# A change to a kernel

A Trainium2 kernel in raw Bass. Each change is traced through the code before it is run; then its result is given, and at the end why.

## The inputs

From the reference program:

~~~python
kernel_name = 'mk_gnn_ffn_d4_gnn_r64_d198d8'
~~~

The reference program's inputs, by name, type and shape:

~~~text
x: float32 [128, 768]
src: int32 [4224]
dst: int32 [4224]
edge_weight: float32 [4224]
L0_gnn_W1: float32 [768, 6144]
L0_gnn_a_src1: float32 [8, 768]
L0_gnn_a_dst1: float32 [8, 768]
L0_gnn_b1: float32 [6144]
L0_gnn_W2: float32 [6144, 768]
L0_gnn_a_src2: float32 [1, 768]
L0_gnn_a_dst2: float32 [1, 768]
L0_gnn_b2: float32 [768]
L0_ffn_v_w: float32 [768]
L0_ffn_v_b: float32 []
L0_ffn_gate_w: float32 [768, 8]
L0_ffn_gate_b: float32 [8]
L0_ffn_w1: float32 [8, 768, 48]
L0_ffn_b1: float32 [8, 48]
L0_ffn_w2: float32 [8, 48, 768]
L0_ffn_b2: float32 [8, 768]
L0_ffn_out_w: float32 [2, 768]
L0_ffn_out_b: float32 [768]
L0_ffn_bk_scale: float32 [768]
L1_gnn_W: float32 [768, 768]
L1_gnn_b: float32 [768]
L1_ffn_Wg: float32 [768, 4]
L1_ffn_bg: float32 [4]
L1_ffn_Wge: float32 [4, 768, 8]
L1_ffn_bge: float32 [4, 8]
L1_ffn_W1: float32 [32, 768, 48]
L1_ffn_b1: float32 [32, 48]
L1_ffn_W2: float32 [32, 48, 768]
L1_ffn_b2: float32 [32, 768]
L2_gnn_Wd: float32 [768, 24]
L2_gnn_bd: float32 [24]
L2_gnn_Wu: float32 [24, 768]
L2_gnn_bu: float32 [768]
L2_gnn_W1: float32 [768, 256]
L2_gnn_b1: float32 [256]
L2_gnn_W2: float32 [256, 768]
L2_gnn_b2: float32 [768]
L2_ffn_w_in: float32 [64, 768]
L2_ffn_g_in: float32 [768]
L2_ffn_w_out: float32 [768, 32]
L2_ffn_g_out: float32 [32]
L3_gnn_W1: float32 [768, 768]
L3_gnn_b1: float32 [768]
L3_gnn_W2: float32 [768, 768]
L3_gnn_b2: float32 [768]
L3_ffn_wq: float32 [768, 768]
L3_ffn_bq: float32 [768]
L3_ffn_wk: float32 [768, 768]
L3_ffn_bk: float32 [768]
L3_ffn_wv: float32 [768, 768]
L3_ffn_bv: float32 [768]
L3_ffn_wo: float32 [768, 768]
L3_ffn_bo: float32 [768]
L3_ffn_ln1_g: float32 [768]
L3_ffn_ln1_b: float32 [768]
L3_ffn_ln2_g: float32 [768]
L3_ffn_ln2_b: float32 [768]
L3_ffn_fc1_w: float32 [48, 768]
L3_ffn_fc1_b: float32 [48]
L3_ffn_fc2_w: float32 [768, 48]
L3_ffn_fc2_b: float32 [768]
L3_ffn_r_ln_g: float32 [768]
L3_ffn_r_ln_b: float32 [768]
L3_ffn_r_in_w: float32 [512, 768]
L3_ffn_r_in_b: float32 [512]
L3_ffn_r_o1_w: float32 [512, 1024]
L3_ffn_r_o1_b: float32 [512]
L3_ffn_r_o2_w: float32 [256, 512]
L3_ffn_r_o2_b: float32 [256]
L3_ffn_r_o3_w: float32 [4, 256]
L3_ffn_r_o3_b: float32 [4]
L3_ffn_lra_down: float32 [3, 256, 768]
L3_ffn_lra_up: float32 [3, 768, 256]
~~~

## The kernel

This version passes the check below. Parts that the changes do not touch are left out, as marked.

~~~python
import concourse.bass as bass
from concourse import mybir
from contextlib import ExitStack
F32 = mybir.dt.float32
BF16 = mybir.dt.bfloat16
I32 = mybir.dt.int32
ALU = mybir.AluOpType
ACT = mybir.ActivationFunctionType
AX = mybir.AxisListType
P = 128
D = 768
C = D // P
# ... lines 13 to 17 left out
WIN = 512
# ... lines 19 to 30 left out
HID2 = 256
BIT = 32
RHD = 512
# ... lines 34 to 39 stand in the diff
for _name, _n in (("gat_b1", 48), ("bq", 6), ("bk", 6), ("ln1_g", 6), ("ln1_b", 6), ("r_ln_g", 6),
                  ("r_ln_b", 6), ("ln2_g", 6), ("ln2_b", 6), ("r_in_b", 4), ("r_o1_b", 4), ("r_o2_b", 2)):
    COLS[_name] = (_at, _at + _n)
# ... lines 43 to 46 left out
for _name, _n in (("l0_b1", H0), ("l2_b1", HID2), ("l0_gate", E0 + 1), ("l1_gate", G1N + G1N * E1N),
                  ("g_out", BIT), ("r_o3_b", 4)):
# ... lines 49 to 73 left out
 U_O, U_DOWN, U_UP) = range(len(UNITS))
def build(nc, a, out):
    ctx = ExitStack()
    with ctx:
        def sb(name, shape, dt=F32):
            return ctx.enter_context(nc.sbuf_tensor(name, shape, dt))
# ... lines 80 to 83 left out
        xb = sb("xb", [P, D])
        xn = sb("xn", [P, D])
        xT = sb("xT", [P, C, P])
        g1 = sb("g1", [P, D])
        g2 = sb("g2", [P, D])
        g3 = sb("g3", [P, D])
        g4 = sb("g4", [P, D])
        h1 = sb("h1", [P, 2 * D])
        h2 = sb("h2", [P, 2 * D])
        avec = sb("avec", [P, 2 * D])
        row0 = sb("row0", [P, D])
        row1 = sb("row1", [P, D])
# ... lines 96 to 102 left out
        att = sb("att", [P, 2, P])
# ... lines 104 to 109 left out
        rstd = sb("rstd", [P, 1])
        mhalf2 = sb("mhalf2", [P, 2])
        mhalf = mhalf2[:, 0:1]
        ones = sb("ones", [P, P])
# ... lines 114 to 119 left out
        desc = sb("desc", [P, E1N])
        comb = sb("comb", [P, 44])
        identb = sb("identb", [P, P], BF16)
# ... lines 123 to 129 stand in the diff
        ewb = sb("ewb", [P, 3, EC], BF16)
        ps = ctx.enter_context(nc.psum_tensor("ps", [P, 8 * WIN], F32))
        def bank(n, w=WIN, off=0, rows_=P):
            return ps[0:rows_, n * WIN + off:n * WIN + off + w]
        def head_psum(par):
            return ps[:, 0:D] if par == 0 else ps[:, WIN + 256:WIN + 256 + D]
        def score_ps(at):
            return ps[:, at * P:(at + 1) * P] if at < 10 else ps[:, (at + 2) * P:(at + 3) * P]
        def hat_at(c):
            return bank(4 + c // 2, P, c % 2 * P) if c < 5 else bank(7, P)
        ident = shiftm[:, P:2 * P]
# ... lines 141 to 153 left out
        S = {}
        def s(name):
            if name not in S:
                S[name] = sem(name)
            return S[name]
# ... lines 159 to 166 left out
        for u, parts in enumerate(UNITS):
            slot = (FIRST_SLOT + u) % SLOTS
# ... lines 169 to 175 stand in the diff
                if part == name:
                    v = ring[0:parts, slot, c0:c0 + n]
                    return v.rearrange(rearr, **kw) if rearr else v
            raise KeyError(name)
# ... lines 180 to 183 left out
        def cell(name, n=1):
            if name not in cell_at:
                cell_at[name] = sum(w for _, w in cell_at.values()), n
            lo, w = cell_at[name]
            assert w == n and lo + n <= 128
            return cells[:, lo:lo + n]
# ... lines 190 to 199 stand in the diff
            lo, hi = COLS[name]
            return cols[:, lo:hi] if i is None else cols[:, lo + i:lo + i + n]
# ... lines 202 to 218 left out
        def _(sp):
            def load_avec(h):
                wait(sp, "alpha_ready", h)
                sp.dma_start(avec[:], a["gat_a"][bass.ds(h, 1), :].broadcast_to([P, 2 * D])).then_inc(S["avec_in"], 16)
# ... lines 223 to 268 left out
            for n, (lo, hi) in enumerate(HALVES):
                sp.wait_ge(s("result_ready"), n + 1)
                sp.dma_start(out[:, lo:hi], xb[:, lo:hi]).then_inc(S["out_done"], 16)
            sp.wait_ge(S["out_done"], 32)
        @block.gpsimd
        def _(pool):
            def link(ins):
                chained(pool, "pool_step", ins)
            def inverse_root(k, root=rstd[:], of=var[:], half=mhalf):
                pool.wait_ge(s("var_ready"), k)
# ... lines 279 to 287 left out
            pool.tensor_copy(identb[:], ident).then_inc(s("constants"), 1)
            link(pool.iota(iotai, [[1, P]], base=0, channel_multiplier=0))
            pool.tensor_copy(iotab, iotai).then_inc(s("constants"), 1)
            pool.memset(ones[:], 1.0).then_inc(s("constants"), 1)
            pool.memset(zrow[:], 0.0).then_inc(s("constants"), 1)
            pool.memset(zT[:], 1.0).then_inc(s("constants"), 1)
# ... lines 294 to 302 left out
            def residual_bias(k, bias):
# ... lines 304 to 306 left out
                else:
                    pool.wait_ge(s("adj_scaled"), 1)
                pool.tensor_tensor(xb[:], x[:], bias, ALU.add).then_inc(s("xb_ready"), 1)
# ... lines 310 to 318 left out
            pool.tensor_tensor(xb[:], x[:], row0[:], ALU.add).then_inc(s("xb_ready"), 1)
# ... lines 320 to 344 left out
            pool.dma_start(g4[0:BIT, :], a["l2_wout"]).then_inc(s("in_wout"), 16)
            pool.wait_ge(S["xb_ready"], 2)
            load_row(row1[:], "l2_b2")
# ... lines 348 to 350 left out
            residual_bias(4, row1[:])
            pool.wait_ge(s("hid1_ready"), 4)
            load_row(avec[:, 0:D], "l3_b1")
            load_row(avec[:, D:2 * D], "bv")
            pool.wait_ge(S["xb_ready"], 3)
            load_row(row1[:], "l3_b2")
            inverse_root(6, twice)
            inverse_root(7)
# ... lines 359 to 365 stand in the diff
        @block.scalar
        def _(act):
            def copy(dst, src):
                return nc.scalar.activation(dst, src, ACT.Copy)
            def link(ins):
                chained(act, "act_step", ins)
            def part_T(k):
                for n in (0, 2):
                    act.wait_ge(s("T_ps"), 3 * k - 2 + n)
                    copy(xT[:, 2 * n:2 * n + 2, :], bank(4 + n, 2 * P).rearrange("p (c n) -> p c n", n=P)) \
# ... lines 376 to 383 left out
            def head_rows(h, par):
# ... lines 385 to 388 left out
                copy(h1[:, par * D:(par + 1) * D], head_psum(par)).then_inc(S["h_rows"], 1)
# ... lines 390 to 393 left out
            def head_attnT(h, par):
                wait(act, "attnT_ps", h + 1)
                copy(attnT[:, par, :], bank(7, P, 384)).then_inc(S["attnT_ready"], 1)
# ... lines 397 to 415 left out
            act.dma_start(row0[:], broadcast_row(a["gat_b2"], D)).then_inc(S["small_in"], 16)
            act.dma_start(row1[:], broadcast_row(a["l1_b"], D)).then_inc(S["small_in"], 16)
# ... lines 418 to 421 left out
            act.dma_start(bias1[0:MLP, 1:2], a["fc1_b"]).then_inc(S["small_in"], 16)
# ... lines 423 to 426 left out
            copy(h1[:, 0:WIN], bank(4)).then_inc(s("gat2_rows"), 1)
# ... lines 428 to 433 left out
            nc.scalar.activation(h1[:, 0:H0], h1[:, 0:H0], ACT.Gelu_apprx_tanh).then_inc(s("gelu0"), 1)
            act.wait_ge(s("hid0_ps"), 1)
            copy(h1[:, H0:2 * H0], ps[:, 4 * WIN:4 * WIN + H0]).then_inc(s("hid0T"), 1)
            act.wait_ge(s("l2_ps"), 1)
            copy(wuT, bank(6, C * (DOWN + 1))).then_inc(s("l2_copied"), 1)
            act.wait_ge(s("l2_ps"), 2)
            copy(up_first, bank(1, HID2, 0, DOWN + 1)).then_inc(s("l2_copied"), 1)
# ... lines 441 to 446 left out
            def hidden_gelu(g):
                act.wait_ge(s("hid1_ready"), g + 1)
                nc.scalar.activation(h1[:, g * H0:(g + 1) * H0], h1[:, g * H0:(g + 1) * H0], ACT.Gelu) \
                    .then_inc(s("gelu1"), 1)
            def hidden_T(g):
                act.wait_ge(s("hid1_ps"), g + 1)
                copy(h2[:, g * H0:(g + 1) * H0], bank(4 + g % 2, H0)).then_inc(s("hid1T"), 1)
# ... lines 454 to 458 left out
            hidden_gelu(3)
            hidden_T(2)
# ... lines 461 to 475 stand in the diff
            act.wait_ge(s("var_ready"), 6)
# ... lines 477 to 483 stand in the diff
                                     ACT.Copy, scale=-1.0).then_inc(s(signal), 1)
            act.wait_ge(s("bits_ps"), 1)
            copy(bitsT[:, 0:D // 2], bank(4, D // 4).bitcast(BF16)).then_inc(s("bitsT_ready"), 1)
# ... lines 487 to 500 stand in the diff
            act.wait_ge(s("mlp_ps"), 2)
            copy(fold_rows, bank(7, 2 * MLP, 2 * P)).then_inc(s("mlp_copied"), 1)
            for c in range(C):
# ... lines 504 to 519 stand in the diff
                    .then_inc(s("eT_ready"), 1)
            for f in range(4):
                act.wait_ge(s("ro1_ps"), f + 1)
                nc.scalar.activation(h1[:, 512 + f * P:512 + (f + 1) * P], bank(6 + f % 2, P), ACT.Gelu,
                                     bias=col("r_o1_b", f)).then_inc(s("h1T_ready"), 1)
            for f in range(2):
                act.wait_ge(s("ro2_ps"), f + 1)
                nc.scalar.activation(h1[:, 1024 + f * P:1024 + (f + 1) * P], bank(f % 2, P), ACT.Gelu,
                                     bias=col("r_o2_b", f)).then_inc(s("h2T_ready"), 1)
            for h in range(AH):
# ... lines 530 to 533 left out
                nc.scalar.activation(h1[:, h * P:(h + 1) * P], score_ps(h), ACT.Exp,
                                     bias=cell("s_negmax", AH)[:, h:h + 1], scale=AD ** -0.5,
                                     accum_out=cell("s_sum", AH)[:, h:h + 1]).then_inc(s("sexp"), 1)
            for g in range(3):
                act.wait_ge(s("pT_ps"), g + 1)
                copy(h2[:, g * 512:(g + 1) * 512], bank((4, 5, 3)[g])).then_inc(s("pT_ready"), 1)
            o_ps = ps[:, 0:AH * P].rearrange("p (c b n) -> p c b n", b=2, n=P)
            for n, (lo, hi) in enumerate(((0, 4), (4, C))):
                act.wait_ge(s("oT_ps"), n + 1)
                copy(xT[0:AD, lo:hi, :], o_ps[0:AD, lo:hi, 0, :]).then_inc(s("o_even_ready"), 1)
            nc.scalar.activation(cell("scrap"), mhalf[:], ACT.Gelu)
            for n in (0, 2):
                act.wait_ge(s("T_ps"), 22 + n)
# ... lines 547 to 555 stand in the diff
            def link(ins):
                chained(dve, "dve_step", ins)
            def statistics(n, src):
                lo, hi = HALVES[n]
# ... lines 560 to 563 left out
            def whiten(k):
                link(nc.vector.bn_aggr(mv[:], stats[:].rearrange("p a b -> p (a b)")))
                nc.vector.tensor_scalar(var[:], mv[:, 1:2], LN_EPS, None, ALU.add).then_inc(s("var_ready"), 1)
# ... lines 567 to 572 left out
            def centre(k):
                link(nc.vector.bn_aggr(mv[:], stats[:].rearrange("p a b -> p (a b)")))
                nc.vector.tensor_scalar(var[:], mv[:, 1:2], LN_EPS, None, ALU.add).then_inc(s("var_ready"), 1)
# ... lines 576 to 613 left out
            def head_softmax(h, par):
# ... lines 615 to 623 left out
                nc.vector.tensor_reduce(soft[:, 1:2], att[:, 1, :], AX.X, ALU.max, negate=True).then_inc(S["negmax"], 1)
# ... lines 625 to 630 left out
            def head_z(h):
# ... lines 632 to 634 left out
                nc.vector.tensor_tensor(g1[:].rearrange("p (c n) -> p c n", n=P),
                                        ps[:, 6 * WIN:6 * WIN + D].rearrange("p (c n) -> p c n", n=P),
                                        b1.unsqueeze(2).broadcast_to([P, C, P]), ALU.add).then_inc(S["z_ready"], 1)
# ... lines 638 to 676 left out
            def weigh_edges(n):
                for at in range(20 * n, min(20 * n + 20, 3 * EC)):
                    e, k = at // 3, at % 3
                    last_ = nc.vector.tensor_scalar(oh_src[:, 1 + k, e, :], iotab, idxb[:, 1, e:e + 1], ewb[:, k, e:e + 1],
                                                    ALU.is_equal, ALU.mult)
                last_.then_inc(s("ew_rows"), 1)
# ... lines 683 to 708 left out
            nc.vector.tensor_copy(h1[:, WIN:D], bank(5, D - WIN)).then_inc(S["h_rows"], 1)
# ... lines 710 to 716 left out
            def add_residual(k, at, base, worth_each=None):
                for n, (lo, hi) in enumerate(HALVES):
                    dve.wait_ge(s("rows_ps"), 2 * k - 1 + n)
                    part = ps[:, at + lo:at + hi]
# ... lines 721 to 812 left out
            scaled(h1[:, 0:H0], bank(0, H0), row("l0_b1")).then_inc(s("hid0_ready"), 1)
# ... lines 814 to 876 left out
            def hidden_bias(g):
                dve.wait_ge(s("hid1_mm"), g + 1)
                scaled(h1[:, g * H0:(g + 1) * H0], bank(g, H0), avec[:, g * H0:(g + 1) * H0]).then_inc(s("hid1_ready"), 1)
# ... lines 880 to 911 left out
            nc.vector.tensor_scalar(w_out_q, g1[0:BIT, :], -1.0, None, ALU.max).then_inc(s("w_quantised"), 1)
# ... lines 913 to 916 left out
            nc.vector.tensor_scalar(g1[0:BIT, :], w_out_q, w_mean, None, ALU.subtract).then_inc(s("w_quantised"), 1)
# ... lines 918 to 922 left out
            nc.vector.tensor_copy(g2[:, 0:HID2], bank(0, HID2)).then_inc(s("node_rows"), 1)
            dve.wait_ge(s("l2_ps"), 5)
            nc.vector.tensor_scalar(g1[:, 0:HID2], bank(1, HID2), 0.0, None, ALU.max).then_inc(s("node_rows"), 1)
# ... lines 926 to 929 left out
            nc.vector.tensor_scalar(var[:], mv[:, 1:2], 1.0 + RMS_EPS, RMS_EPS * LN_EPS, ALU.mult, ALU.add) \
                .then_inc(s("var_ready"), 1)
# ... lines 932 to 936 left out
            def integers(dst, tmp, root, n, parts):
# ... lines 938 to 949 left out
                for k, (lo, hi) in enumerate(cuts):
                    dve.wait_ge(S["dve_step"], used["dve_step"] - parts + k + 1)
                    nc.vector.tensor_scalar(dst[:, lo:hi], tmp[:, lo:hi], -128.0, None, ALU.max).then_inc(s("bits_ready"), 1)
            def quantise(k, dst, src, gain, n, tmp):
                link(nc.vector.tensor_tensor_reduce(tmp, src, src, 1.0, 0.0, ALU.mult, ALU.add, square))
                nc.vector.tensor_scalar(var[:], square, 1.0 / n, RMS_EPS, ALU.mult, ALU.add).then_inc(s("var_ready"), 1)
# ... lines 956 to 963 left out
            dve.wait_ge(s("bits_ps"), 2)
            nc.vector.tensor_copy(bitsT[:, D // 2:D], bank(5, D // 4).bitcast(BF16)).then_inc(s("bitsT_ready"), 1)
            worth_of(0, cell("unit_in"))
            dve.wait_ge(s("bit_ps"), 1)
            nc.vector.tensor_scalar(g1[:, 0:2 * BIT], bank(6, 2 * BIT), cell("unit_in"), None, ALU.mult).then_inc(s("gated"), 1)
            expd, y = g1[:, 2 * BIT:3 * BIT], g1[:, 3 * BIT:4 * BIT]
            dve.wait_ge(s("gated"), 1)
            link(nc.vector.tensor_tensor(y, g1[:, 0:BIT], g1[:, BIT:2 * BIT], ALU.mult))
# ... lines 972 to 974 left out
            link(nc.vector.tensor_tensor(y, y, expd, ALU.mult))
            bits_y = h2[:, 0:BIT // 2].bitcast(BF16)
# ... lines 977 to 991 stand in the diff
            link(nc.vector.bn_aggr(mv[:], stats[:].rearrange("p a b -> p (a b)")))
            nc.vector.tensor_scalar(both_var[:, 1:2], mv[:, 1:2], 1.0 + LN_EPS, LN_EPS * LN_EPS, ALU.mult, ALU.add) \
                .then_inc(s("var_ready"), 1)
            nc.vector.tensor_scalar(both_var[:, 0:1], mv[:, 1:2], LN_EPS, None, ALU.add).then_inc(s("var_ready"), 1)
# ... lines 996 to 999 left out
            affine_T("zhatT_ps", xT[:].rearrange("p c n -> p (c n)"), "r_ln", "xrT_ready")
            affine_T("zhatT_ps", g1, "ln1", "xaT_ready")
            link(nc.vector.tensor_scalar(xn[:], x[:], mv[:, 0:1], both_root[:, 0:1], ALU.subtract, ALU.mult))
# ... lines 1003 to 1015 left out
            lg, bit, nbit, sel = cell("router_logits", 4), cell("bits", 2), cell("not_bits", 2), cell("selected", 3)
# ... lines 1017 to 1022 left out
            nc.vector.tensor_tensor(sel[:, 2:3], bit[:, 0:1], nbit[:, 1:2], ALU.mult).then_inc(s("router_done"), 1)
# ... lines 1024 to 1040 left out
            nc.vector.tensor_tensor(g4[:], ps[:, 6 * WIN:6 * WIN + D], avec[:, D:2 * D], ALU.add).then_inc(s("v_ready"), 1)
# ... lines 1042 to 1045 left out
            for n, (lo, hi) in enumerate(((0, 4), (4, C))):
                dve.wait_ge(s("oT_ps"), n + 1)
                nc.vector.tensor_copy(xT[AD:P, lo:hi, :], o_ps[AD:P, lo:hi, 1, :]).then_inc(s("o_odd_ready"), 1)
            for n, (lo, hi) in enumerate(HALVES):
                dve.wait_ge(s("wo_ps"), n + 1)
                nc.vector.scalar_tensor_tensor(out=g1[:, lo:hi], in0=ps[:, 4 * WIN + lo:4 * WIN + hi],
                                               scalar=bit[:, 0:1], in1=g3[:, lo:hi], op0=ALU.mult, op1=ALU.add) \
# ... lines 1053 to 1056 left out
            nc.vector.tensor_scalar(var[:], mv[:, 1:2], LN_EPS, None, ALU.add).then_inc(s("var_ready"), 1)
            dve.wait_ge(s("T_ps"), 23)
            nc.vector.tensor_copy(xT[:, 2:4, :], bank(7, 2 * P).rearrange("p (c n) -> p c n", n=P)) \
                .then_inc(s("T_inner_ready"), 1)
            shift = cell("mean_share")
            dve.wait_ge(s("rstd_ready"), 10)
            link(nc.vector.tensor_scalar(shift, mv[:, 0:1], rstd[:], -1.0, ALU.mult, ALU.mult))
# ... lines 1064 to 1087 stand in the diff
                    .then_inc(s("result_ready"), 1)
        @block.tensor
        def _(pe):
            mm, tr = nc.tensor.matmul, nc.tensor.transpose
            def stay_warm(n, spare=7):
                some = shiftm[:].bitcast(BF16)
                for _ in range(n):
                    mm(bank(spare), some[:, 0:P], some[:, 0:WIN], start=True, stop=True)
            def warm_until(n, name, value):
                stay_warm(n)
                pe.wait_ge(s(name), value)
            def T_at(c):
                return bank(4 + c // 2, P, c % 2 * P)
            def transpose_rows(src, name, before):
                for c in range(C):
                    if c in before:
                        pe.wait_ge(s(name), before[c])
                    last = tr(T_at(c), src[:, c * P:(c + 1) * P], ident)
                    if c % 2:
                        last.then_inc(s("T_ps"), 1)
# ... lines 1108 to 1114 left out
            def transpose_hats(src, name, signal):
                for c in range(C):
                    if c % 3 == 0:
                        pe.wait_ge(s(name), 1 + c // 3)
                    last = tr(hat_at(c), src[:, c * P:(c + 1) * P], ident)
# ... lines 1120 to 1123 left out
            def wait_T(k, c):
                if c in (0, 4):
                    pe.wait_ge(s("T_outer_ready"), 2 * k - 1 + c // 4)
# ... lines 1127 to 1136 stand in the diff
                wait_unit(pe, u)
                w = unit(u, name, "p (c n) -> p c n", c=C)
                for lo, hi in HALVES:
                    if between is not None and lo > 0:
                        between()
                    for c in range(C):
                        if lo == 0:
                            wait_T(k, c)
                        last = mm(ps[:, at + lo:at + hi], xT[:, c, :], w[:, c, lo:hi], start=(c == 0), stop=(c == C - 1))
                    last.then_inc(s(signal), 1)
            def head_product(n, par, in_value, after_first=None, halfway=None):
# ... lines 1148 to 1151 left out
                at = 0 if par == 0 else WIN + 256
# ... lines 1153 to 1169 left out
            def turn_attention(h):
                wait(pe, "attn_ready", h + 1)
                wait(pe, "attnT_ready", h)
                tr(bank(7, P, 384), att[:, 1, :], ident).then_inc(S["attnT_ps"], 1)
# ... lines 1174 to 1195 left out
            def turn_adjacency(n, adjT):
                pe.wait_ge(s("adj_half"), n + 1)
                tr(bank(3, P), adjT[:], ident).then_inc(s("adj_ps"), 1)
# ... lines 1199 to 1252 left out
            for lo, hi in HALVES:
                mm(ps[:, lo:hi], attnT[:, 0, :], h1[:, lo:hi], start=True, stop=True).then_inc(s("rows_ps"), 1)
# ... lines 1255 to 1301 left out
            tr(bank(7, P, 0, 11), comb[:, 0:11], ident).then_inc(s("combT_ps"), 1)
            pe.wait_ge(s("combT_ready"), 1)
            pe.wait_ge(s("tail_ready"), 1)
            for lo, hi in HALVES:
                mm(ps[:, 2 * WIN + lo:2 * WIN + hi], combT[0:11, :], g3[0:11, lo:hi], start=False, stop=True) \
                    .then_inc(s("rows_ps"), 1)
# ... lines 1308 to 1326 left out
            def hidden(g):
# ... lines 1328 to 1331 left out
                for c in range(C):
                    last_ = mm(bank(g, H0), xT[:, c, :], weights[:, c, lo:lo + H0], start=(c == 0), stop=(c == C - 1))
                last_.then_inc(s("hid1_mm"), 1)
            def turn_hidden(g):
# ... lines 1336 to 1338 left out
                for c in range(3):
                    last_ = tr(bank(4 + g % 2, P, c * P), h1[:, g * H0 + c * P:g * H0 + (c + 1) * P], ident)
                last_.then_inc(s("hid1_ps"), 1)
            def hidden_out(g):
# ... lines 1343 to 1346 left out
                for lo, hi in HALVES:
                    for c in range(3):
                        last_ = mm(ps[:, lo:hi], h2[:, g * H0 + c * P:g * H0 + (c + 1) * P],
                                   weights[:, 3 * (g % 2) + c, lo:hi], start=False, stop=(g == 3 and c == 2))
                    if g == 3:
                        last_.then_inc(s("rows_ps"), 1)
# ... lines 1353 to 1356 left out
            tr(bank(7, P, 0, 32), comb[:, 0:32], ident).then_inc(s("combT_ps"), 1)
# ... lines 1358 to 1363 left out
            for lo, hi in HALVES:
# ... lines 1365 to 1369 left out
            mm(bank(7, 1, P), ones[:], cell("w_abs", 2)[:, 0:1], start=True, stop=True)
            mm(bank(7, 1, P + 1), ones[0:BIT, :], cell("w_abs", 2)[0:BIT, 1:2], start=True, stop=True) \
# ... lines 1372 to 1375 left out
            pe.wait_ge(s("w_quantised"), 3)
            for c in range(C):
# ... lines 1378 to 1392 stand in the diff
            for c in range(C):
                wait_T(5, c)
                last = mm(bank(7, P, 0, DOWN), w[:, c, :], xT[:, c, :], start=(c == 0), stop=(c == C - 1))
            last.then_inc(s("l2_ps"), 1)
            w = unit(U_L2, "l2_w1", "p (c n) -> p c n", c=C)
            for c in range(C):
                mm(bank(0, HID2), xT[:, c, :], w[:, c, :], start=(c == 0), stop=False)
            pe.wait_ge(s("l2_copied"), 3)
            mm(bank(0, HID2), zT[0:DOWN + 1, :], up_first, start=False, stop=True).then_inc(s("l2_ps"), 1)
            mm(bank(1, HID2), ones[0:1, :], row("l2_b1")[0:1, :], start=True, stop=False)
            pe.wait_ge(s("node_rows"), 1)
            mm(bank(1, HID2), adj2T[:], g2[:, 0:HID2], start=False, stop=True).then_inc(s("l2_ps"), 1)
            pe.wait_ge(s("node_rows"), 2)
# ... lines 1406 to 1409 left out
            w = unit(U_L2, "l2_w2", "p (c n) -> p c n", c=2)
            for lo, hi in HALVES:
# ... lines 1412 to 1429 stand in the diff
                    pe.wait_ge(s("bits_ready"), 1 + c // 3)
# ... lines 1431 to 1469 stand in the diff
                last = mm(bank(7, MLP, 0, 2), cols[:, lo:lo + C + 1:C], fc1w[:, c, :], start=(c == 0), stop=(c == C - 1))
            last.then_inc(s("mlp_ps"), 1)
# ... lines 1472 to 1479 stand in the diff
            pe.wait_ge(s("mlp_copied"), 1)
            mm(bank(7, MLP, 2 * P), ident[0:2, 0:1].broadcast_to([2, P]), fold_row, start=True, stop=True)
            mm(bank(7, MLP, 2 * P + MLP), ident[0:2, 1:2].broadcast_to([2, P]), fold_row, start=True, stop=False)
# ... lines 1483 to 1498 stand in the diff
                    if emptied is not None and o >= 2:
                        pe.wait_ge(s(emptied), o - 1)
# ... lines 1501 to 1503 left out
                    for c in range(chunks):
                        last_ = mm(to, weights[:, c, o * P:(o + 1) * P], operand(c), start=(c == 0), stop=(c == chunks - 1))
# ... lines 1506 to 1512 stand in the diff
            wait_unit(pe, U_Q)
            pe.wait_ge(s("xaT_ready"), 2)
            pe.wait_ge(s("mlp_copied"), 5)
            product_T(unit(U_Q, "wq", "p (c n) -> p c n", c=C), 2, C, lambda c: g1[:, c * P:(c + 1) * P], "q_ps")
            wait_unit(pe, U_RO1)
            pe.wait_ge(s("gmean_ready"), 1)
            gmean = cell("router_mean", 4)
            def node_or_mean(c):
                return h1[:, c * P:(c + 1) * P] if c < 4 else gmean[:, c - 4:c - 3].broadcast_to([P, P])
            product_T(unit(U_RO1, "r_o1", "p (c n) -> p c n", c=8), 6, 4, node_or_mean, "ro1_ps", emptied="h1T_ready")
            wait_unit(pe, U_K)
            product_T(unit(U_K, "wk", "p (c n) -> p c n", c=C), 4, C, lambda c: g1[:, c * P:(c + 1) * P], "k_ps")
# ... lines 1525 to 1557 left out
            for at in range(AH):
                h = POSITION.index(at)
                if at % 4 == 0:
                    pe.wait_ge(s("pT_ready"), at // 4 + 1)
# ... lines 1562 to 1566 left out
            w = unit(U_O, "wo", "p (c n) -> p c n", c=C)
            for lo, hi in HALVES:
                for c in range(C):
# ... lines 1570 to 1572 left out
                    last = mm(ps[:, 4 * WIN + lo:4 * WIN + hi], xT[:, c, :], w[:, c, lo:hi], start=(c == 0), stop=(c == C - 1))
                last.then_inc(s("wo_ps"), 1)
            for c in range(C):
                if c % 4 == 0:
                    pe.wait_ge(s("h_res"), 1 + c // 4)
                last = tr(bank((6, 7, 4)[c // 2], P, c % 2 * P), g1[:, c * P:(c + 1) * P], ident)
# ... lines 1579 to 1603 stand in the diff
    return np.ascontiguousarray(w.reshape(k // P, P, n).transpose(1, 0, 2).reshape(P, k // P * n))
def lay_out(np, i):
# ... lines 1606 to 1664 left out
~~~

## The check

Each version is built for the chip and then run in the instruction-level simulator with its race detector on. The run must end, and the outputs must be finite and agree with the reference within bounds. A version can fail by a data race, a semaphore race, a deadlock, NaN or inf, wrong values, a read of memory that it has not written, or a refusal by the build. The simulator fills memory that was never written with NaN and refuses most reads of bytes that still belong to an earlier tile.

## Change 1, to the kernel above

~~~diff
--- before.py
+++ after.py
@@ -34,6 +34,7 @@
 AH, AD = 12, 64
 MLP = 48
 HALVES = ((0, WIN), (WIN, D))
+EVEN = D // 2
 POSITION = [0, 4, 1, 5, 2, 6, 3, 7, 8, 10, 9, 11]
 COLS = {}
 _at = 0
@@ -123,7 +124,7 @@
         combT = sb("combT", [32, P])
         cells = sb("cells", [P, 128])
         bias1 = sb("bias1", [P, 2])
-        zT = sb("zT", [64, P])
+        zT = sb("zT", [P, P])
         idx = sb("idx", [P, 2, EC], I32)
         idxb = sb("idxb", [P, 2, EC], BF16)
         ew = sb("ew", [P, 2, EC])
@@ -169,7 +170,7 @@
             filled[slot] += 16 * len(parts)
             landed.append((slot, filled[slot]))
         released = [("l0_weights_used", 1), ("rows_ps", 6), ("hid1_mm", 2), ("hid1_mm", 4), ("w2a_used", 1),
-                    ("rows_ps", 8), ("rows_ps", 10), ("early_ps", 6), ("rows_ps", 14)]
+                    ("rows_ps", 8), ("rows_ps", 10), ("early_ps", 3), ("rows_ps", 14)]
         def unit(u, name, rearr=None, **kw):
             slot = landed[u][0]
             for part, c0, parts, n in UNITS[u]:
@@ -190,10 +191,13 @@
         twice, both_var, both_root = cell("twice"), cell("both_var", 2), cell("both_root", 2)
         fc1w = unit(U_RO1, "fc1", "p (c n) -> p c n", c=C)
         fold_row = tk[0:2].rearrange("p a b -> p (a b)")[:, 0:MLP]
-        fold_rows, mlp = att[:, 0, 0:2 * MLP], att[:, 1, 0:MLP + 1]
-        fc2T, join = h1[:, 0:C * (MLP + 1)], row1[0:MLP + 1, :]
-        woT, wo_mid = h1[:, 512:512 + C * BIT], h1[0:BIT, D:2 * D]
-        yT_scaled = zT[0:BIT, :]
+        fold_rows, mlp = att[:, 0, 0:2 * MLP], att[:, 1, :]
+        fc2T = h1[:, 0:C * (MLP + 1)]
+        lower, upper = slice(0, MLP + 1), slice(64, 64 + MLP + 1)
+        woT, wo_mid = h1[:, 512:512 + C * BIT], h1[:, D:D + P + 64]
+        y_four = g1[:, 2 * P:3 * P]
+        def even(at, n):
+            return bank(at + n, EVEN)
         adj_scaled = adj2T
         wuT, up_first = attnT[:].rearrange("p a b -> p (a b)")[:, 0:C * (DOWN + 1)], att[0:DOWN + 1].rearrange("p a b -> p (a b)")
         def col(name, i=None, n=1):
@@ -359,7 +363,8 @@
             inverse_root(8)
             pool.wait_ge(s("in_l3_b2"), 16)
             residual_bias(6, row1[:])
-            pool.dma_start(row0[0:MLP + 1, :], a["fc2"]).then_inc(s("in_fc2"), 16)
+            pool.dma_start(row0[lower, :], a["fc2"]).then_inc(s("in_fc2"), 16)
+            pool.dma_start(row0[upper, EVEN:D], a["fc2"][:, EVEN:D]).then_inc(s("in_fc2"), 16)
             inverse_root(10, both_root, both_var, mhalf2[:])
             load_row(avec[:, 0:D], "bo")
             inverse_root(11)
@@ -461,15 +466,13 @@
             hidden_T(3)
             act.wait_ge(s("early_ps"), 1)
             copy(woT, bank(7, C * BIT)).then_inc(s("early_copied"), 1)
-            def middle_weights(n):
-                act.wait_ge(s("early_ps"), (2, 3, 6)[n])
-                copy(wo_mid[:, n * 256:(n + 1) * 256], bank((3, 2, 7)[n], 256, 0, BIT)).then_inc(s("early_copied"), 1)
             part_T(5)
             act.wait_ge(s("l2_ps"), 3)
             act.wait_ge(s("constants"), 6)
             nc.scalar.activation(zT[0:DOWN, :], bank(7, P, 0, DOWN), ACT.Relu, bias=bias1[0:DOWN, 0:1]) \
                 .then_inc(s("l2_copied"), 1)
-            middle_weights(0)
+            act.wait_ge(s("early_ps"), 2)
+            copy(wo_mid, bank(3, P + 64)).then_inc(s("early_copied"), 1)
             act.wait_ge(s("l2_ps"), 6)
             copy(g3[:, 0:HID2], bank(2, HID2)).then_inc(s("l2_copied"), 1)
             nc.scalar.activation(cell("scrap"), mhalf[:], ACT.Exp)
@@ -477,7 +480,6 @@
             for lo, hi in ((0, D // 2), (D // 2, D)):
                 nc.scalar.activation(xn[:, lo:hi], x[:, lo:hi], ACT.Identity, bias=mv[:, 0:1], scale=-1.0) \
                     .then_inc(s("early_copied"), 1)
-            middle_weights(1)
             for n, signal in enumerate(("T_outer_ready", "T_inner_ready", "T_outer_ready")):
                 act.wait_ge(s("T_ps"), 16 + n)
                 nc.scalar.activation(xT[:, 2 * n:2 * n + 2, :], bank(4 + n, 2 * P).rearrange("p (c n) -> p c n", n=P),
@@ -487,14 +489,12 @@
             act.wait_ge(s("gated"), 1)
             nc.scalar.activation(g1[:, 2 * BIT:3 * BIT], g1[:, BIT:2 * BIT], ACT.Exp, scale=-1.0).then_inc(s("gate_exp"), 1)
             act.wait_ge(s("bits_ps"), 4)
-            copy(yT_scaled, bank(6, P, 2 * P, BIT)).then_inc(s("early_copied"), 1)
-            act.wait_ge(s("early_ps"), 5)
-            copy(g1[:, 0:WIN], bank(2)).then_inc(s("early_copied"), 1)
-            middle_weights(2)
+            copy(zT[:], bank(6, P, 2 * P)).then_inc(s("early_copied"), 1)
+            for n in range(2):
+                act.wait_ge(s("early_ps"), 4 + n)
+                copy(g1[:, n * EVEN:(n + 1) * EVEN], even(2, n)).then_inc(s("early_copied"), 1)
             act.wait_ge(s("early_ps"), 7)
-            copy(g1[:, WIN:D], bank(3, D - WIN)).then_inc(s("early_copied"), 1)
-            act.wait_ge(s("early_ps"), 9)
-            nc.scalar.activation(xn[:, WIN:D], bank(3, D - WIN), ACT.Relu).then_inc(s("early_copied"), 1)
+            nc.scalar.activation(xn[:, EVEN:D], even(2, 1), ACT.Relu).then_inc(s("early_copied"), 1)
             act.wait_ge(s("mlp_ps"), 1)
             copy(fold_row, bank(7, MLP, 0, 2)).then_inc(s("mlp_copied"), 1)
             part_T(7)
@@ -504,16 +504,13 @@
                 nc.scalar.activation(fc1w[:, c, :], fc1w[:, c, :], ACT.Copy, scale=col("ln2_g", c))
             act.wait_ge(s("mlp_ps"), 3)
             copy(fc2T, bank(7, C * (MLP + 1))).then_inc(s("mlp_copied"), 1)
-            def join_out(n):
-                lo, hi = HALVES[n]
-                act.wait_ge(s("mlp_ps"), 4 + n)
-                copy(join[:, lo:hi], ps[0:MLP + 1, 2 * WIN + lo:2 * WIN + hi]).then_inc(s("mlp_copied"), 1)
             nc.scalar.activation(cell("scrap"), mhalf[:], ACT.Gelu)
             act.wait_ge(s("xb_ready"), 4)
-            join_out(0)
+            act.wait_ge(s("mlp_ps"), 4)
+            for part in (lower, upper):
+                copy(row1[part, 0:EVEN], ps[part, 2 * WIN:2 * WIN + EVEN]).then_inc(s("mlp_copied"), 1)
             affine_T("zhatT_ps", xT[:].rearrange("p c n -> p (c n)"), "r_ln", "xrT_ready")
             affine_T("zhatT_ps", g1, "ln1", "xaT_ready")
-            join_out(1)
             for f in range(4):
                 act.wait_ge(s("rin_ps"), f + 1)
                 nc.scalar.activation(h1[:, f * P:(f + 1) * P], bank(f % 2, P), ACT.Gelu, bias=col("r_in_b", f)) \
@@ -547,9 +544,9 @@
                 copy(xT[:, 2 * n:2 * n + 2, :], bank((6, 7, 4)[n], 2 * P).rearrange("p (c n) -> p c n", n=P)) \
                     .then_inc(s("T_outer_ready"), 1)
             act.wait_ge(s("mlp_rows"), 1)
-            nc.scalar.activation(mlp[:, 0:MLP], mlp[:, 0:MLP], ACT.Gelu).then_inc(s("mlp_copied"), 1)
-            act.wait_ge(s("mlp_ps"), 7)
-            copy(zT[0:MLP + 1, :], bank(5, P, 2 * P, MLP + 1)).then_inc(s("mlp_copied"), 1)
+            nc.scalar.activation(fold_rows[:, 0:MLP], fold_rows[:, MLP:2 * MLP], ACT.Gelu).then_inc(s("mlp_copied"), 1)
+            act.wait_ge(s("mlp_ps"), 6)
+            copy(zT[:], bank(5, P, 2 * P)).then_inc(s("mlp_copied"), 1)
             part_T(9)
         @block.vector
         def _(dve):
@@ -977,15 +974,16 @@
             quantise(7, bits_y, y, row("g_out"), BIT, g1[:, 4 * BIT:5 * BIT])
             worth_of(1, cell("unit_out"))
             dve.wait_ge(s("bits_ready"), 3)
-            nc.vector.tensor_scalar(y, bits_y, cell("unit_out"), None, ALU.mult).then_inc(s("bits_ready"), 1)
+            nc.vector.tensor_scalar(y_four.rearrange("p (a b) -> p a b", b=BIT), bits_y.unsqueeze(1).broadcast_to([P, 4, BIT]),
+                                    cell("unit_out"), None, ALU.mult).then_inc(s("bits_ready"), 1)
             dve.wait_ge(s("bits_ps"), 3)
             nc.vector.tensor_copy(bitsT[0:BIT, 0:P], ps[0:BIT, 4 * WIN:4 * WIN + P // 2].bitcast(BF16)) \
                 .then_inc(s("bitsT_ready"), 1)
             add_residual(6, 0, x, cell("unit_out"))
             whiten(8)
             nc.vector.tensor_scalar(adj_scaled[:], adj1T[:], rstd[:], None, ALU.mult).then_inc(s("adj_scaled"), 1)
-            dve.wait_ge(s("early_ps"), 8)
-            nc.vector.tensor_scalar(xn[:, 0:WIN], bank(2), 0.0, None, ALU.max).then_inc(s("node_rows"), 1)
+            dve.wait_ge(s("early_ps"), 6)
+            nc.vector.tensor_scalar(xn[:, 0:EVEN], even(2, 0), 0.0, None, ALU.max).then_inc(s("node_rows"), 1)
             part_T(7)
             dve.wait_ge(S["xb_ready"], 4)
             add_residual(7, 0, xb)
@@ -1064,24 +1062,27 @@
             dve.wait_ge(s("mlp_copied"), 2)
             link(nc.vector.scalar_tensor_tensor(out=fold_rows[:, MLP:2 * MLP], in0=fold_rows[:, 0:MLP], scalar=shift,
                                                 in1=fold_rows[:, MLP:2 * MLP], op0=ALU.mult, op1=ALU.add))
-            dve.wait_ge(s("mlp_ps"), 6)
-            nc.vector.scalar_tensor_tensor(out=mlp[:, 0:MLP], in0=bank(5, MLP), scalar=rstd[:],
+            dve.wait_ge(s("mlp_ps"), 5)
+            nc.vector.scalar_tensor_tensor(out=fold_rows[:, MLP:2 * MLP], in0=bank(5, MLP), scalar=rstd[:],
                                            in1=fold_rows[:, MLP:2 * MLP], op0=ALU.mult, op1=ALU.add) \
                 .then_inc(s("mlp_rows"), 1)
-            link(nc.vector.tensor_copy(mlp[:, MLP:MLP + 1], bit[:, 1:2]))
-            dve.wait_ge(s("mlp_copied"), 6)
-            nc.vector.tensor_scalar(mlp[:, 0:MLP], mlp[:, 0:MLP], bit[:, 1:2], None, ALU.mult).then_inc(s("mlp_rows"), 1)
+            link(nc.vector.tensor_copy(mlp, bit[:, 1:2].broadcast_to([P, P])))
+            dve.wait_ge(s("mlp_copied"), 5)
+            nc.vector.tensor_scalar(mlp.rearrange("p (a b) -> p a b", b=64)[:, :, 0:MLP],
+                                    fold_rows[:, 0:MLP].unsqueeze(1).broadcast_to([P, 2, MLP]), bit[:, 1:2], None, ALU.mult) \
+                .then_inc(s("mlp_rows"), 1)
             link(nc.vector.tensor_tensor(xb[:], x[:], g1[:], ALU.add))
-            for k in range(3):
-                if k != 1:
-                    dve.wait_ge(s("rank_ps"), 1 + k // 2)
-                last = nc.vector.tensor_scalar(g4[:, 256 * k:256 * k + 256], ps[:, 2 * WIN + 256 * k:2 * WIN + 256 * k + 256],
-                                               sel[:, k:k + 1], None, ALU.mult)
-                last.then_inc(s("rank_rows"), 1)
+            for k, lo, hi in ((0, 0, 256), (1, 256, EVEN), (1, EVEN, 512), (2, 512, D)):
+                n = lo // EVEN
+                if lo % EVEN == 0:
+                    dve.wait_ge(s("rank_ps"), 1 + n)
+                nc.vector.tensor_scalar(g4[:, lo:hi], even(2, n)[:, lo - n * EVEN:hi - n * EVEN], sel[:, k:k + 1], None,
+                                        ALU.mult).then_inc(s("rank_rows"), 1)
             part_T(9)
-            for n, (lo, hi) in enumerate(HALVES):
-                dve.wait_ge(s("mlp_ps"), 8 + n)
-                link(nc.vector.tensor_tensor(xb[:, lo:hi], ps[:, lo:hi], xb[:, lo:hi], ALU.add))
+            for n in range(2):
+                dve.wait_ge(s("mlp_ps"), 7 + n)
+                link(nc.vector.tensor_tensor(xb[:, n * EVEN:(n + 1) * EVEN], even(0, n), xb[:, n * EVEN:(n + 1) * EVEN],
+                                             ALU.add))
             for n, (lo, hi) in enumerate(HALVES):
                 dve.wait_ge(s("final_ps"), n + 1)
                 nc.vector.tensor_tensor(xb[:, lo:hi], ps[:, 2 * WIN + lo:2 * WIN + hi], xb[:, lo:hi], ALU.add) \
@@ -1127,10 +1128,10 @@
                 if c == 2:
                     pe.wait_ge(s("T_inner_ready"), k)
             def turn_fc2():
-                pe.wait_ge(s("in_fc2"), 16)
+                pe.wait_ge(s("in_fc2"), 32)
                 pe.wait_ge(s("mlp_copied"), 2)
                 for c in range(C):
-                    last_ = tr(bank(7, MLP + 1, c * (MLP + 1)), row0[0:MLP + 1, c * P:(c + 1) * P],
+                    last_ = tr(bank(7, MLP + 1, c * (MLP + 1)), row0[lower, c * P:(c + 1) * P],
                                ident[0:MLP + 1, 0:MLP + 1])
                 last_.then_inc(s("mlp_ps"), 1)
             def product(k, u, name, at, signal, between=None):
@@ -1378,15 +1379,16 @@
                 last = tr(bank(7, BIT, c * BIT), g1[0:BIT, c * P:(c + 1) * P], ident[0:BIT, 0:BIT])
             last.then_inc(s("early_ps"), 1)
             hidden_out(3)
-            def middle_weights(n):
-                w = unit(U_L3A, "l3_w1", "p (c n) -> p c n", c=C)
-                for c in range(C):
-                    last_ = mm(bank((3, 2, 7)[n], 256, 0, BIT), woT[:, c * BIT:(c + 1) * BIT],
-                               w[:, c, n * 256:(n + 1) * 256], start=(c == 0), stop=(c == C - 1))
-                last_.then_inc(s("early_ps"), 1)
             wait_unit(pe, U_L3A)
             pe.wait_ge(s("early_copied"), 1)
-            middle_weights(0)
+            w = unit(U_L3A, "l3_w1", "p (c n) -> p c n", c=C)
+            quarter = D // 4
+            for c in range(C):
+                for t in range(4):
+                    last = mm(ps[t * BIT:(t + 1) * BIT, 3 * WIN:3 * WIN + quarter], woT[:, c * BIT:(c + 1) * BIT],
+                              w[:, c, t * quarter:(t + 1) * quarter], start=(c == 0), stop=(c == C - 1),
+                              tile_position=(0, t * BIT))
+            last.then_inc(s("early_ps"), 1)
             transpose_rows(xn, "xn_ready", in_halves(5))
             wait_unit(pe, U_L2)
             w = unit(U_L2, "l2_wd", "p (c n) -> p c n", c=C)
@@ -1412,18 +1414,15 @@
                 for c in range(2):
                     last = mm(ps[:, lo:hi], g3[:, c * P:(c + 1) * P], w[:, c, lo:hi], start=(c == 0), stop=(c == 1))
                 last.then_inc(s("rows_ps"), 1)
-            middle_weights(1)
             transpose_rows(xn, "early_copied", {0: 3, 3: 4})
             w = unit(U_L3A, "l3_w1", "p (c n) -> p c n", c=C)
             def early(n, chunks):
-                lo, hi = HALVES[n]
                 for c in chunks:
                     if n == 0:
                         wait_T(6, c)
-                    last_ = mm(ps[:, 2 * WIN + lo:2 * WIN + hi], xT[:, c, :], w[:, c, lo:hi], start=(c == 0), stop=False)
+                    last_ = mm(even(2, n), xT[:, c, :], w[:, c, n * EVEN:(n + 1) * EVEN], start=(c == 0), stop=False)
                 return last_
-            pe.wait_ge(s("early_copied"), 5)
-            early(0, range(0, 3))
+            early(0, range(0, 4))
             pe.wait_ge(s("constants"), 2)
             for c in range(C):
                 if c % 3 == 0:
@@ -1431,39 +1430,36 @@
                 last = tr(bank(4 + c // 3, P // 2, c % 3 * P // 2).bitcast(BF16), bits[:, c * P:(c + 1) * P], identb[:])
                 if c % 3 == 2:
                     last.then_inc(s("bits_ps"), 1)
-            early(0, range(3, 4))
+            early(0, range(4, C))
+            early(1, range(0, 1))
             pe.wait_ge(s("bitsT_ready"), 2)
             for c in range(C):
                 last = mm(bank(6, 2 * BIT), bitsT[:, c * P:(c + 1) * P], w_in_q[:, c * 2 * BIT:(c + 1) * 2 * BIT],
                           start=(c == 0), stop=(c == C - 1))
             last.then_inc(s("bit_ps"), 1)
-            early(0, range(4, C))
-            early(1, range(C)).then_inc(s("early_ps"), 1)
+            early(1, range(1, C)).then_inc(s("early_ps"), 1)
             pe.wait_ge(s("bits_ready"), 3)
             tr(ps[0:BIT, 4 * WIN:4 * WIN + P // 2].bitcast(BF16), h2[:, 0:BIT // 2].bitcast(BF16), identb[:]) \
                 .then_inc(s("bits_ps"), 1)
             pe.wait_ge(s("bits_ready"), 4)
-            tr(bank(6, P, 2 * P, BIT), g1[:, 3 * BIT:4 * BIT], ident).then_inc(s("bits_ps"), 1)
+            tr(bank(6, P, 2 * P), y_four, ident).then_inc(s("bits_ps"), 1)
             pe.wait_ge(s("bitsT_ready"), 3)
             for lo, hi in HALVES:
                 mm(ps[:, lo:hi], bitsT[0:BIT, 0:P], w_out_q[:, lo:hi], start=True, stop=True).then_inc(s("rows_ps"), 1)
-            def middle_share(lo, hi):
-                mm(ps[:, 2 * WIN + lo:2 * WIN + hi], yT_scaled, wo_mid[:, lo:hi], start=False, stop=True) \
-                    .then_inc(s("early_ps"), 1)
-            def middle_rows(lo, hi):
-                mm(ps[:, 2 * WIN + lo:2 * WIN + hi], ones[0:1, :], avec[0:1, lo:hi], start=True, stop=False)
-                pe.wait_ge(s("adj_scaled"), 1)
-                mm(ps[:, 2 * WIN + lo:2 * WIN + hi], adj_scaled[:], g1[:, lo:hi], start=False, stop=True) \
-                    .then_inc(s("early_ps"), 1)
-            pe.wait_ge(s("early_copied"), 6)
-            middle_share(0, WIN)
-            middle_weights(2)
-            pe.wait_ge(s("early_copied"), 8)
-            middle_share(WIN, D)
+            pe.wait_ge(s("early_copied"), 5)
+            for t in range(4):
+                last = mm(even(2, t // 2)[:, t % 2 * quarter:(t % 2 + 1) * quarter], zT[t * BIT:(t + 1) * BIT, :],
+                          wo_mid[t * BIT:(t + 1) * BIT, :], start=False, stop=(t % 2 == 1), tile_position=(t * BIT, 0))
+                if t % 2:
+                    last.then_inc(s("early_ps"), 1)
             pe.wait_ge(s("in_l3_b1"), 16)
-            middle_rows(0, WIN)
-            pe.wait_ge(s("early_copied"), 9)
-            middle_rows(WIN, D)
+            for n in range(2):
+                pe.wait_ge(s("early_copied"), 6 + n)
+                mm(even(2, n), ones[0:1, :], avec[0:1, n * EVEN:(n + 1) * EVEN], start=True, stop=False)
+            warm_until(5, "var_ready", 8)
+            warm_until(3, "adj_scaled", 1)
+            for n in range(2):
+                mm(even(2, n), adj_scaled[:], g1[:, n * EVEN:(n + 1) * EVEN], start=False, stop=True).then_inc(s("early_ps"), 1)
             wait_unit(pe, U_RO1)
             for c in range(C):
                 lo = COLS["ln2_g"][0] + c
@@ -1472,8 +1468,8 @@
             for c in range(C):
                 if c == 0:
                     pe.wait_ge(s("node_rows"), 3)
-                if c == 4:
-                    pe.wait_ge(s("early_copied"), 10)
+                if c == 3:
+                    pe.wait_ge(s("early_copied"), 8)
                 last = mm(T_at(c), xn[:, c * P:(c + 1) * P], adj1T[:], start=True, stop=True)
                 if c % 2:
                     last.then_inc(s("T_ps"), 1)
@@ -1483,16 +1479,14 @@
             mm(bank(7, MLP, 2 * P + MLP), bias1[0:MLP, 1:2].broadcast_to([MLP, P]), ident[0:MLP, 0:MLP], start=False,
                stop=True).then_inc(s("mlp_ps"), 1)
             product(7, U_L3B, "l3_w2", 0, "rows_ps", between=turn_fc2)
-            def join_half(n):
-                lo, hi = HALVES[n]
-                w = unit(U_DOWN, "down", "p (c n) -> p c n", c=C)
-                for c in range(C):
-                    last_ = mm(ps[0:MLP + 1, 2 * WIN + lo:2 * WIN + hi], fc2T[:, c * (MLP + 1):(c + 1) * (MLP + 1)],
-                               w[:, c, lo:hi], start=(c == 0), stop=(c == C - 1))
-                last_.then_inc(s("mlp_ps"), 1)
             wait_unit(pe, U_DOWN)
             pe.wait_ge(s("mlp_copied"), 3)
-            join_half(0)
+            w = unit(U_DOWN, "down", "p (c n) -> p c n", c=C)
+            for c in range(C):
+                for n, part in enumerate((lower, upper)):
+                    last = mm(ps[part, 2 * WIN:2 * WIN + EVEN], fc2T[:, c * (MLP + 1):(c + 1) * (MLP + 1)],
+                              w[:, c, n * EVEN:(n + 1) * EVEN], start=(c == 0), stop=(c == C - 1), tile_position=(0, 64 * n))
+            last.then_inc(s("mlp_ps"), 1)
             def product_T(weights, first_bank, outs, operand, signal, emptied=None):
                 chunks = weights.shape[1]
                 for o in range(outs):
@@ -1506,7 +1500,7 @@
                     if emptied is not None or o == outs - 1:
                         last_.then_inc(s(signal), 1)
             transpose_hats(g1, "zhat_ready", "zhatT_ps")
-            join_half(1)
+            stay_warm(4, 3)
             wait_unit(pe, U_RIN)
             pe.wait_ge(s("xrT_ready"), 2)
             product_T(unit(U_RIN, "r_in", "p (c n) -> p c n", c=C), 0, 4, lambda c: xT[:, c, :], "rin_ps", emptied="eT_ready")
@@ -1579,25 +1573,26 @@
                 if c % 2:
                     last.then_inc(s("T_ps"), 1)
             w = unit(U_DOWN, "down", "p (c n) -> p c n", c=C)
-            for lo, hi in HALVES:
+            for n in range(2):
                 for c in range(C):
-                    if lo == 0:
+                    if n == 0:
                         wait_T(8, c)
-                    if lo == 0 and c == 4:
+                    if n == 0 and c == 4:
                         for k in range(C):
                             last = mm(bank(5, MLP), xT[:, k, :], fc1w[:, k, :], start=(k == 0), stop=(k == C - 1))
                         last.then_inc(s("mlp_ps"), 1)
-                    if lo > 0 and c == 3:
+                    if n == 1 and c == 4:
                         pe.wait_ge(s("mlp_rows"), 2)
-                        tr(bank(5, P, 2 * P, MLP + 1), mlp, ident).then_inc(s("mlp_ps"), 1)
-                    mm(ps[:, 2 * WIN + lo:2 * WIN + hi], xT[:, c, :], w[:, c, lo:hi], start=(c == 0), stop=False)
-            pe.wait_ge(s("mlp_copied"), 7)
-            for lo, hi in HALVES:
-                mm(ps[:, 2 * WIN + lo:2 * WIN + hi], zT[0:MLP + 1, :], join[:, lo:hi], start=False, stop=True) \
+                        tr(bank(5, P, 2 * P), mlp, ident).then_inc(s("mlp_ps"), 1)
+                    mm(even(2, n), xT[:, c, :], w[:, c, n * EVEN:(n + 1) * EVEN], start=(c == 0), stop=False)
+            pe.wait_ge(s("mlp_copied"), 6)
+            for n, part in enumerate((lower, upper)):
+                mm(even(2, n), zT[part, :], row1[part, 0:EVEN], start=False, stop=True, tile_position=(64 * n, 0)) \
                     .then_inc(s("rank_ps"), 1)
-            for lo, hi in HALVES:
-                mm(ps[:, lo:hi], zT[0:MLP + 1, :], row0[0:MLP + 1, lo:hi], start=True, stop=True).then_inc(s("mlp_ps"), 1)
-            transpose_rows(g4, "rank_rows", {0: 1, 2: 2, 4: 3})
+            for n, part in enumerate((lower, upper)):
+                mm(even(0, n), zT[part, :], row0[part, n * EVEN:(n + 1) * EVEN], start=True, stop=True,
+                   tile_position=(64 * n, 0)).then_inc(s("mlp_ps"), 1)
+            transpose_rows(g4, "rank_rows", {0: 1, 2: 2, 3: 3, 4: 4})
             product(9, U_UP, "up", 2 * WIN, "final_ps")
 def chunked(np, w):
     k, n = w.shape
~~~

### Trace

1. The diff in order.
 - `EVEN` = 384. `zT` grows from [64,P] to [P,P].
 - `released` names `early_ps` 3.
 - `mlp` becomes `att[:,1,:]`. `join` goes, and `lower` = 0:49, `upper` = 64:113 come. `wo_mid` becomes h1[:,768:960], `y_four` is g1[:,256:384], `even(at,n)` is a 384-wide bank.
 - Pool: a second fc2 load into row0[64:113,384:768], `in_fc2` up to 32.
 - ACT: `middle_weights` and `join_out` go; one `wo_mid` copy, two full `zT` copies, two g1 copies, two row1 copies, and a gelu from fold_rows upper to fold_rows lower come.
 - DVE: four copies of y, `early_ps` 6, the rows of `mlp`, four rank pieces, even halves at the end.
 - PE: column tiles into bank 3, row tiles into banks 2 and 3, warm-up matmuls, column tiles into bank 2 for the join, row tiles at the end, a new `mlp_copied` wait.

2. `early_ps` recounted. woT gives 1, the four-tile product 2, `early(1, range(1, C))` 3, the shares 4 and 5, the adjacency rows 6 and 7. ACT waits 1, 2, 4, 5, 7; DVE waits 6. The last read of U_L3A is at 3, which matches `("early_ps", 3)`. These agree.

3. `early_copied` recounted. woT 1, wo_mid 2, the two xn halves 3 and 4, zT 5, g1 halves 6 and 7, xn upper 8. PE waits 1, then {0:3, 3:4}, then 5, 6+n, and 8 at c == 3 (column 384). Each wait meets its producer.

4. Four column tiles in bank 3. Does a `start` in one tile wipe another? Tile t writes partitions 32t to 32t+31, columns 0 to 191. The Trainium skill's PSUM page clears bits per bank and 32-partition quadrant, so the four groups are independent. The output start partition equals the column position, 32t. Closed. wo_mid covers h1 columns 768:960; `hidden_T(2)` already waited for PE's reading of that group.

5. y_four. bits_y is repeated four times into g1[:,256:384], away from the temporaries at 64:160. The transpose puts copy t on partitions 32t onward, and zT takes all 128 rows. The g1 copies by ACT come after `bits_ps` 4, so the transpose has read y_four by then. Values match: share t uses quarter t.

6. The shares themselves: `even(2, t // 2)[:, t % 2 * quarter:...]`, with `tile_position=(t * BIT, 0)`.
 - t=0: rows 0:32, bank 2, columns 0:192.
 - t=1: rows 32:64, bank 2, columns 192:384.
 - t=2 and t=3: rows 64 and 96, both bank 3.
 Is anything between t=0 and t=1 that orders them? No wait stands there. The Trainium skill's PSUM page says two TensorE writes from different row tiles into one bank and quadrant can collide even at disjoint columns. This is a bank conflict on the chip; whether the detector models it is not settled by the code. It stays open as a possible fault.

7. Warm-up matmuls. `stay_warm(5)` and (3) write bank 7; its earlier l2 content has been copied (`l2_copied` 3 was awaited), and `mlp_ps` 1 comes later on PE. `stay_warm(4, 3)` writes bank 3, whose last reader, the Relu into xn[:,EVEN:D], was awaited at `early_copied` 8. Closed.

8. fc2. Both loads add 16 each, and PE waits for the full 32, so both have landed. The upper load holds columns 384:768, as used by the second final matmul. The join writes partitions 0:49 and 64:113 of bank 2, in different quadrants; row1 then gets both parts.

9. `mlp_ps` recounted. fold_row 1, fold_rows 2, turn_fc2 3, the join now only once, 4, the `bank(5, MLP)` product 5, the transpose of mlp 6, the last pair 7 and 8. ACT waits 1, 2, 3, 4, 6; DVE waits 5, 7, 8. All agree, one lower than before from the join onward.

10. `mlp_copied` recounted on the same footing. `copy(fold_row, ...)` 1, `copy(fold_rows, ...)` 2, `copy(fc2T, ...)` 3. Then
 `for part in (lower, upper): copy(row1[part, 0:EVEN], ...).then_inc(s("mlp_copied"), 1)`
 runs twice and gives 4 and 5. PE's unchanged `pe.wait_ge(s("mlp_copied"), 5)` before the q product agrees with that. The gelu therefore gives 6, and the final zT copy 7. The old code had the same numbers: two join_out copies, gelu 6, zT 7.

11. Does DVE's new wait cover the gelu? It says `dve.wait_ge(s("mlp_copied"), 5)`, and then reads `fold_rows[:, 0:MLP]`. The value is 5 since the row1 copies, long before attention. The gelu waits `mlp_rows` 1, then writes `fold_rows[:, 0:MLP]` from `fold_rows[:, MLP:2 * MLP]`. After raising `mlp_rows` to 1, DVE only does the chained fill of `mlp`, passes the wait, and reads att columns 0:48 while ACT may not have written them. No other wait on ACT stands between these lines. The read and the write are unordered, and the bytes may still be the fold weights.

12. Does PE's `pe.wait_ge(s("mlp_copied"), 6)` cover zT? It is met by the gelu alone. The following matmuls read `zT[part, :]`, and ACT writes zT with the seventh increment, after `mlp_ps` 6. PE issued that transpose itself during n == 1, c == 4, so only two products (c=4, 5) separate it from the read. Nothing orders ACT's copy before PE's read: a second race, on zT. `mlp_copied` is raised by ACT alone in the printed lines, in its own order, so this is a target one too low rather than ambiguous increments.

13. Could it hang instead? Both waits are lower than what arrives, so nothing is stuck. rank_rows 1 to 4 match the DVE pieces ending at 256, 384, 512, 768 and PE's {0:1, 2:2, 3:3, 4:4}: block 2 spans 256:384, block 3 384:512. No fault there. zT is fully written by the memset, so no unwritten bytes are read.

14. Ranking. The missing order for the gelu's output, then for zT, holds on every schedule, since no semaphore carries it; the row tiles of step 6 would add a bank conflict of the same class. Wrong values would follow too, but the race detector should report the unordered accesses first. The forecast is a data race.

Verdict before the run: it fails with a data race (chance of passing: 4 in 100).

### Result

The version failed with a data race.

~~~text
PsumBankConflict: PSUM bank conflict (core 0): PE WRITE(ps) and the earlier PE WRITE(ps) both use PSUM bank 2, partitions 0-31, and nothing orders them: the earlier instruction is PE instruction #613 and engine PE is only synchronized with PE instructions through #610. PSUM collision: two Tensor Engine matmuls from different row tiles (stationary operands at SBUF partitions 0 and 32, tiling mode 32x128) write the same PSUM bank quadrant (partitions 0-127 and 0-127) without ordering. The PE array runs different row tiles of one tiling mode concurrently; on trn2 this is NRT error 1004 (PSUM_COLLISION) at 4 or more fp32 columns per matmul and silently wrong sums at 1-2 columns.
Prior Instruction I-2302 :  PE Matmult wait:S[early_copied]>=5 out=[dt.float32@ps_set+1024:[[4096, 128], [1, 192]]] in=[dt.float32@h1_set+768:[[1536, 32], [1, 192]], dt.float32@zT_set:[[128, 32], [1, 128]]] start_tensor_calc=False stop_tensor_calc=False tile_size=(32, 128) tile_position=(0, 0) 
Current Instruction I-2303 :  PE Matmult out=[dt.float32@ps_set+1216:[[4096, 128], [1, 192]]] in=[dt.float32@h1_set+49920:[[1536, 32], [1, 192]], dt.float32@zT_set+4096:[[128, 32], [1, 128]]] start_tensor_calc=False stop_tensor_calc=True tile_size=(32, 128) tile_position=(32, 0)  update:S[early_ps]++1
~~~

## Trying a fix

Step 6 left this fault open: I-2302 is share t=0, I-2303 is t=1, and the row tiles at 0 and 32 both write bank 2 with no wait between. Shares 2 and 3 repeat it in bank 3. A completion wait must separate each pair. Steps 11 and 12 also need targets 6 and 7.

~~~diff
--- before.py
+++ after.py
@@ -1068,5 +1068,5 @@
                 .then_inc(s("mlp_rows"), 1)
             link(nc.vector.tensor_copy(mlp, bit[:, 1:2].broadcast_to([P, P])))
-            dve.wait_ge(s("mlp_copied"), 5)
+            dve.wait_ge(s("mlp_copied"), 6)
             nc.vector.tensor_scalar(mlp.rearrange("p (a b) -> p a b", b=64)[:, :, 0:MLP],
                                     fold_rows[:, 0:MLP].unsqueeze(1).broadcast_to([P, 2, MLP]), bit[:, 1:2], None, ALU.mult) \
@@ -1448,9 +1448,10 @@
                 mm(ps[:, lo:hi], bitsT[0:BIT, 0:P], w_out_q[:, lo:hi], start=True, stop=True).then_inc(s("rows_ps"), 1)
             pe.wait_ge(s("early_copied"), 5)
-            for t in range(4):
+            for t in (0, 2, 1, 3):
+                if t == 1:
+                    pe.wait_ge(s("share_step"), 2)
                 last = mm(even(2, t // 2)[:, t % 2 * quarter:(t % 2 + 1) * quarter], zT[t * BIT:(t + 1) * BIT, :],
                           wo_mid[t * BIT:(t + 1) * BIT, :], start=False, stop=(t % 2 == 1), tile_position=(t * BIT, 0))
-                if t % 2:
-                    last.then_inc(s("early_ps"), 1)
+                last.then_inc(s("early_ps") if t % 2 else s("share_step"), 1)
             pe.wait_ge(s("in_l3_b1"), 16)
             for n in range(2):
@@ -1586,5 +1587,5 @@
                         tr(bank(5, P, 2 * P), mlp, ident).then_inc(s("mlp_ps"), 1)
                     mm(even(2, n), xT[:, c, :], w[:, c, n * EVEN:(n + 1) * EVEN], start=(c == 0), stop=False)
-            pe.wait_ge(s("mlp_copied"), 6)
+            pe.wait_ge(s("mlp_copied"), 7)
             for n, part in enumerate((lower, upper)):
                 mm(even(2, n), zT[part, :], row1[part, 0:EVEN], start=False, stop=True, tile_position=(64 * n, 0)) \
~~~

Shares 0 and 2 use different banks and raise share_step to 2; only then do shares 1 and 3 write those banks. early_ps still reaches 4 at share 1 and 5 at share 3, so the ACT waits hold. The gelu makes mlp_copied 6 and the zT copy 7, and what each of them waits for (`mlp_rows` 1, `mlp_ps` 6) is issued ahead of the wait that depends on it, so no deadlock follows. The remaining risks are a left-out line and the open stop flags of shares 0 and 2. Chance of passing: 85 in 100.

The patched version passed the check.

The run confirms that the two waves of shares pass the check; the patched version was not run on a chip. The patch cures the collision. It gives up the overlap of shares 0 and 2 with shares 1 and 3, and share 1 waits for share 2 as well. "A completion wait must separate each pair" is too strong: one row tile per bank would also do. The targets 6 and 7 were not tested alone.

## Why change 1 failed

The rule is in the message and in the Trainium skill's PSUM page: different row tiles of one tiling mode must not write one bank and quadrant at once, and queue order is not enough for them. The base kernel's `middle_share` was safe because `yT_scaled` kept both shares at partitions 0 to 31, one row tile, and each share also had a bank of its own. A chip would be harmed: at 192 columns, at least 4, both sources give error 1004.

The trace in hindsight. The outcome was reached mainly by another cause. Step 6 had the exact pair and the right page, but left it "a possible fault". Step 14 is false where it puts "the gelu's output" first and says the tiles only "would add a bank conflict": the message reports bank 2, and no semaphore orders that pair on any schedule either. The result settles step 6's doubt: the detector models row tiles.

Steps 10 to 12 recount correctly: the gelu makes `mlp_copied` 6 and the last zT copy 7, while the failing version waits for 5 and 6. By the code that is a second fault, but no run reported it or tested it alone. The patched version waits for 6 and 7.

To carry over. When a change splits a matmul into row tiles with different `tile_position` rows, list the PSUM bank and quadrants of each trip: two different row tiles of one tiling mode that write one bank and quadrant need an order between them beyond queue order, even at disjoint columns.
